# A change to a kernel

A Trainium2 kernel in raw Bass. Each change is traced through the code before it is run; then its result is given, and at the end why.

## The inputs

The reference program's inputs, by name, type and shape:

~~~text
x: float32 [50000, 256]
src: int32 [50000]
dst: int32 [50000]
edge_attr_20: float32 [50000, 20]
edge_attr_3: float32 [50000, 3]
edge_attr_64: float32 [50000, 64]
edge_weight: float32 [50000]
L0_gnn_W: float32 [256, 256]
L0_gnn_b: float32 [256]
L1_gnn_W: float32 [256, 256]
L1_gnn_a_src: float32 [8, 32]
L1_gnn_a_dst: float32 [8, 32]
L1_gnn_edge_W: float32 [256, 3]
L1_gnn_edge_b: float32 [256]
L1_gnn_bias: float32 [256]
L2_gnn_W_fc: float32 [256, 256]
L2_gnn_W_e: float32 [64, 256]
L2_gnn_attn_h: float32 [8, 32]
L2_gnn_attn_e: float32 [8, 32]
L2_gnn_attn_t: float32 [8, 32]
L2_gnn_bias: float32 [8, 32]
L3_gnn_Wf1: float32 [20, 256]
L3_gnn_bf1: float32 [256]
L3_gnn_Wf2: float32 [256, 256]
L3_gnn_bf2: float32 [256]
L3_gnn_Wu1: float32 [256, 256]
L3_gnn_bu1: float32 [256]
L3_gnn_Wu2: float32 [256, 256]
L3_gnn_bu2: float32 [256]
L3_gnn_gamma: float32 [256]
L3_gnn_beta: float32 [256]
~~~

## The kernel

This version passes the check below. Parts that the changes do not touch are left out, as marked.

~~~python
from contextlib import ExitStack
import concourse.bass as bass
from concourse import mybir
P = 128
D = 256
H = 8
HD = D // H
HW = HD + 1
VW = H * HW
SW = VW + H
TW = SW + H
DW = D + 2 * H
K = D // P
# ... lines 14 to 22 left out
def signal(stage, s):
    sems, _, dmas = stage
    return sems[s if dmas else 0]
def done(stage, i, s, back=0):
    sems, slots, dmas = stage
    if dmas:
        return sems[(s - back) % slots], (i + ((s - back) // slots + 1)) * (16 * dmas)
    return sems[0], i * slots + (s - back + 1)
# ... lines 31 to 38 left out
def build(nc, N, x, src, srcT, dst, dst_next, ew, rbfT, attr3T, attr64T, w0T, b0, w1T, w1, a1, encW, bias1,
# ... lines 40 to 49 left out
    def semaphore(name):
        return nc.alloc_semaphore(fresh(name))
    def stage_of(name, slots, dmas=0):
        return [semaphore(f"{name}{s}") for s in range(slots if dmas else 1)], slots, dmas
    def sbuf(name, shape, dt):
        return nc.sbuf_tensor(fresh(name), shape, dt)
    def psum(name, shape, dt):
        return nc.psum_tensor(fresh(name), shape, dt)
    marks = nc.alloc_semaphore("marks")
    def hold(e, sem, value):
        if isinstance(value, int) and value <= 0:
            return
        e.wait_ge(sem, value)
        if e.engine in alone:
            e.sem_inc(marks, 1)
# ... lines 65 to 68 left out
    T, S0, S = dram("T", NP, D), dram("S0", NP + P, D), dram("S", NP + P, SW)
# ... lines 70 to 74 left out
    with ExitStack() as keep:
# ... lines 76 to 83 left out
        ident, before, earlier, chain, chainT, penT = [sb(n, [P, P]) for n in ("ident", "before", "earlier", "chain", "chainT", "penT")]
# ... lines 85 to 88 left out
        b0s, b1s, b2s, bf2s = [sb(n, [P, D]) for n in ("b0s", "b1s", "b2s", "bf2s")]
# ... lines 90 to 92 left out
        def setup():
            with ExitStack() as ctx:
                def tmp(name, shape, dt=F32):
                    return ctx.enter_context(sbuf(name, shape, dt))
                def sem(name):
                    return semaphore(name)
# ... lines 99 to 117 left out
                psF = ctx.enter_context(psum("psF", [P, K, 16], F32))
                psG = ctx.enter_context(psum("psG", [P, K, 16], F32))
                psE = ctx.enter_context(psum("psE", [P, 16], F32))
                loaded, zeroed, iotas, prep, tr, folds, onehot, summed, filled, rooted, parted = [sem(n) for n in (
# ... lines 122 to 132 left out
                with nc.Block() as block:
# ... lines 134 to 164 left out
                        def link(ins):
                            n[0] += 1
                            ins.then_inc(prep, 1)
                            e.wait_ge(prep, n[0])
# ... lines 169 to 212 left out
                    def _(e):
                        e.wait_ge(prep, 12)
                        e.wait_ge(iotas, 12)
                        e.transpose(psT[:], firstf[:].to_broadcast([P, P]), ident[:]).then_inc(tr, 1)
# ... lines 217 to 273 left out
                        def link(ins):
                            n[0] += 1
                            ins.then_inc(clamped, 1)
                            e.wait_ge(clamped, n[0])
# ... lines 278 to 305 left out
        def hop_edges(hop, cleared_table):
            table = (x.rearrange("p c d -> (p c) d"), T)[hop]
            with ExitStack() as ctx:
                G, NS, LAG = 2, 4, 3
                R = C // (G * NS)
                tiles = lambda n, w, dt=F32: [ctx.enter_context(sbuf(f"{n}{s}", [P, G, w], dt)) for s in range(NS)]
                rows, sums = tiles("rows", D), tiles("sums", D)
                gathered, stored = stage_of("gathered", NS, G), stage_of("stored", NS, 1)
                weighted, summed = stage_of("weighted", NS), stage_of("summed", NS)
                steps = semaphore("steps")
                started, filled = semaphore("started"), semaphore("filled")
# ... lines 317 to 322 left out
                with nc.Block() as block:
                    @block.sync
                    def _(e):
                        def stage(i, s):
# ... lines 327 to 331 left out
                            e.dma_start(nodes(cleared_table)[:, c, :], zero[:, 0:D].rearrange("p (g d) -> p g d", g=1).to_broadcast([P, G, D])).then_inc(filled, 16)
                        def store(i, s):
                            c = bass.ds(i * (G * NS) + s * G, G)
                            hold(e, *done(summed, i, s))
                            e.dma_start(nodes(S0)[:, c, :], sums[s][:]).then_inc(signal(stored, s), 16)
# ... lines 337 to 362 left out
                    def _(e):
                        for s in range(NS):
                            ins = e.memset(sums[s][:], 0.0)
                        ins.then_inc(started, 1)
                        e.wait_ge(started, 1)
                        def add(i, s):
                            hold(e, *done(weighted, i, s))
                            hold(e, *done(stored, i, s, NS))
                            for k in range(G):
                                last = sums[s][:, k - 1, 0:D] if k else sums[(s - 1) % NS][:, G - 1, 0:D]
                                ins = e.scalar_tensor_tensor(sums[s][:, k, 0:D], last, same[:, bass.ds(i * (G * NS) + (s * G + k), 1)],
                                                             rows[s][:, k, :], ALU.mult, ALU.add)
# ... lines 375 to 377 left out
                            ins.then_inc(signal(summed, s), 1)
                            hold(e, *done(summed, i, s))
# ... lines 380 to 383 left out
                        def mask(i, s):
                            hold(e, *done(found, i, s))
                            for k in range(G):
                                c = i * (G * NS) + s * G + k
                                ins = e.scalar_tensor_tensor(picked[s][:, k, :], cols[:], src_col[:, c:c + 1], psL[s % 2][:, k, 0:C],
                                                             ALU.is_equal, ALU.mult, accum_out=dsrc[:, c:c + 1])
                            ins.then_inc(signal(masked, s), 1)
                        def multiply(i, s):
# ... lines 392 to 394 left out
                            e.tensor_tensor(factor[s][:, :, 0], dsrc[:, c], w_sb[:, c], ALU.mult)\
# ... lines 396 to 407 left out
                with nc.Block() as block:
                    own, ps = ctx.enter_context(sbuf("own", [P, D], F32)), ctx.enter_context(psum("psC", [P, D], F32))
                    fetched, cleared, carried, fixed, put, reweighed = [semaphore(n) for n in (
                        "fetched", "cleared", "carried", "fixed", "put", "reweighed")]
                    @block.vector
                    def _(e):
# ... lines 414 to 417 left out
                        if hop == 0:
                            e.scalar_tensor_tensor(w_next[:], dsrc[:], 0.5, dsrc[:], ALU.mult, ALU.mult).then_inc(reweighed, 1)
                            e.wait_ge(reweighed, 1)
                            e.scalar_tensor_tensor(w_next[:], w_next[:], 0.5, dsrc[:], ALU.add, ALU.mult).then_inc(reweighed, 1)
                            e.wait_ge(reweighed, 2)
                            e.tensor_tensor(w_next[:], w_next[:], w_sb[:], ALU.mult)
                    @block.tensor
                    def _(e):
                        e.matmul(ps[:], chain[:], sums[NS - 1][:, G - 1, 0:D], start=True, stop=True).then_inc(carried, 1)
# ... lines 427 to 434 left out
        def hop_nodes():
            with ExitStack() as ctx:
                G, NS = 2, 4
                R = C // (G * NS)
                tiles = lambda n: [ctx.enter_context(sbuf(f"{n}{s}", [P, G, D], F32)) for s in range(NS)]
                xt, st, yt = tiles("xt"), tiles("st"), tiles("yt")
                loaded, gathered, stored, mixed = stage_of("loaded", NS, 1), stage_of("gathered", NS, G), stage_of("stored", NS, 1), stage_of("mixed", NS)
                with nc.Block() as block:
# ... lines 443 to 463 left out
                    def _(e):
                        def mix(i, s):
# ... lines 466 to 468 left out
                            for k in range(G):
                                c = i * (G * NS) + s * G + k
                                ins = e.scalar_tensor_tensor(yt[s][:, k, :], st[s][:, k, :], ca[:, c:c + 1], xt[s][:, k, :], ALU.mult, ALU.add)
                            ins.then_inc(signal(mixed, s), 1)
                        unrolled(R, NS, [(mix, 0)])
        def norm_of(ctx, NS, G, z, y):
            t = lambda n, w: [ctx.enter_context(sbuf(f"{n}{s}", [P, G, w], F32)) for s in range(NS)]
# ... lines 476 to 489 left out
            def ln_root(e, i, s):
                hold(e, *done(measured, i, s))
                e.activation(sd[s][:, :, 0], mean_var[s][:, :, 1], ACT.Sqrt, bias=epsc[:]).then_inc(signal(rooted, s), 1)
            def ln_invert(e, i, s):
                hold(e, *done(rooted, i, s))
                e.reciprocal(rsd[s][:, :, 0], sd[s][:, :, 0]).then_inc(signal(recip, s), 1)
            def ln_shift(e, i, s):
                hold(e, *done(recip, i, s))
                e.scalar_tensor_tensor(shift[s][:, :, 0], mean_var[s][:, :, 0], -1.0, rsd[s][:, :, 0], ALU.mult, ALU.mult)\
                    .then_inc(signal(inverted, s), 1)
            def ln_apply(e, i, s, finished):
                hold(e, *done(inverted, i, s))
                for k in range(G):
                    ins = e.activation(y[s][:, k, :], z[s][:, k, :], ACT.Identity, bias=shift[s][:, k, :], scale=rsd[s][:, k, :])
                ins.then_inc(signal(finished, s), 1)
            return ln_stats, ln_measure, ln_root, ln_invert, ln_shift, ln_apply
        def layer_nodes(layer):
            xin = x if layer == 0 else nodes((X1, X2)[layer - 1])
            xout = nodes((X1, X2, X3)[layer])
            table = layer < 2
            with ExitStack() as ctx:
                G, NS = 2, 4
                R = C // (G * NS)
                tiles = lambda n, w: [ctx.enter_context(sbuf(f"{n}{s}", [P, G, w], F32)) for s in range(NS)]
# ... lines 514 to 526 stand in the diff
                names = "combined weighed biased mixed rectified turned copied product summed normed turnedx copiedx tabled evened".split()
# ... lines 528 to 534 stand in the diff
                ln_stats, ln_measure, ln_root, ln_invert, ln_shift, ln_apply = norm_of(ctx, NS, G, z, xo)
                with nc.Block() as block:
                    @block.sync
                    def _(e):
                        def load(i, s):
                            c = bass.ds(i * (G * NS) + s * G, G)
                            hold(e, *done(st_["mixed"], i, s, NS))
                            hold(e, *done(st_["biased"], i, s, NS))
                            e.dma_start(xt[s][:], xin[:, c, :]).then_inc(signal(loaded, s), 16)
                            if layer == 0:
# ... lines 545 to 549 left out
                        def gather(i, s):
                            hold(e, *done(st_["mixed"], i, s, NS))
                            for k in range(G):
                                c = i * (G * NS) + s * G + k
                                e.indirect_dma_start(st[s][:, k, :], None, sums_table, bass.IndirectOffsetOnAxis(ap=last_i[:, c:c + 1], axis=0))\
                                    .then_inc(signal(gathered, s), 16)
                        unrolled(R, NS, [(gather, 0)])
# ... lines 557 to 562 stand in the diff
                                .then_inc(signal(st_["biased"], s), 1)
                        if table:
                            for s in range(NS):
                                ins = e.memset(tt[s][:, :, 0:VW].rearrange("p g (h w) -> p g h w", h=H)[:, :, :, HD:HW], 1.0)
                            ins.then_inc(ones, 1)
                        def combine(i, s):
                            hold(e, *done(gathered, i, s))
                            if layer == 0:
                                hold(e, *done(loaded, i, s))
                                for k in range(G):
                                    ins = e.scalar_tensor_tensor(yt[s][:, k, :], yt[s][:, k, :], cb[:, bass.ds(i * (G * NS) + (s * G + k), 1)],
# ... lines 574 to 584 stand in the diff
                                for k in range(G):
                                    ins = e.scalar_tensor_tensor(yt[s][:, k, :], yt[s][:, k, :], dinv[:, bass.ds(i * (G * NS) + (s * G + k), 1)],
                                                                 xt[s][:, k, :], ALU.mult, ALU.add)
# ... lines 588 to 597 stand in the diff
                                hold(e, *done(st_["normed"], i, s, NS))
# ... lines 599 to 606 stand in the diff
                                  + ([(invert_weights, 0)] if layer else [])
                                  + [(lambda i, s: ln_stats(e, i, s, st_["summed"]), ADD), (lambda i, s: ln_shift(e, i, s), APPLY),
                                     (mix, 0), (lambda i, s: ln_measure(e, i, s), ADD)])
                    @block.scalar
                    def _(e):
                        def rectify(i, s):
                            hold(e, *done(st_["mixed"], i, s))
                            e.activation(yt[s][:], yt[s][:], ACT.Relu, scale=0.5).then_inc(signal(st_["rectified"], s), 1)
# ... lines 615 to 618 left out
                        def copy_turned_x(i, s):
                            hold(e, *done(st_["turnedx"], i, s))
                            hold(e, *done(st_["tabled"], i, s, NS))
                            e.copy(xT[s][:].rearrange("p g d -> p (g d)"), psX[s % 2][:]).then_inc(signal(st_["copiedx"], s), 1)
                        def tabled_rows(i, s):
                            hold(e, *done(st_["tabled"], i, s))
                            hold(e, *done(stored_t, i, s, NS))
                            for k in range(G):
                                e.copy(tt[s][:, k, 0:VW].rearrange("p (h w) -> p h w", h=H)[:, :, 0:HD],
                                       psV[k][:, 0:D].rearrange("p (h d) -> p h d", h=H))
                                ins = e.copy(tt[s][:, k, VW:TW], psV[k][:, D:DW])
                            ins.then_inc(signal(st_["evened"], s), 1)
                        def apply(i, s):
# ... lines 632 to 634 left out
                            ln_apply(e, i, s, st_["normed"])
                        def store(i, s):
                            c = bass.ds(i * (G * NS) + s * G, G)
                            hold(e, *done(st_["normed"], i, s))
                            e.dma_start(xout[:, c, :], xo[s][:]).then_inc(signal(stored, s), 16)
                        def store_table(i, s):
                            c = bass.ds(i * (G * NS) + s * G, G)
                            hold(e, *done(st_["evened"], i, s))
                            if layer == 0:
# ... lines 644 to 647 left out
                        stages = [(rectify, 0), (copy_turned, TURN)] if layer == 0 else []
                        stages += [(lambda i, s: ln_root(e, i, s), ADD), (apply, APPLY), (store, APPLY + 1)]
                        if table:
                            stages += [(copy_turned_x, TURNX), (tabled_rows, TABLE), (store_table, TABLE + 1)]
                            e.wait_ge(ones, 1)
# ... lines 653 to 656 left out
                    def _(e):
# ... lines 658 to 662 left out
                        def turn_r(i, s):
                            hold(e, *done(st_["rectified"], i, s))
                            hold(e, *done(st_["copied"], i, s, 2))
                            turn(i, s, yt[s], psR[s % 2], st_["turned"])
                        def product(i, s):
                            hold(e, *done(st_["copied"], i, s))
                            hold(e, *done(st_["summed"], i, s, 2))
# ... lines 670 to 674 left out
                        def turn_x(i, s):
                            hold(e, *done(st_["normed"], i, s))
                            hold(e, *done(st_["copiedx"], i, s, 2))
                            turn(i, s, xo[s], psX[s % 2], st_["turnedx"])
# ... lines 679 to 686 left out
                        stages = [(turn_r, TURN), (product, PRODUCT)] if layer == 0 else []
# ... lines 688 to 691 left out
        def attention_edges(layer):
            with ExitStack() as ctx:
                G, NS, LAG = 2, 4, 3
                R = C // (G * NS)
                tiles = lambda n, w, dt=F32, p=P: [ctx.enter_context(sbuf(f"{n}{s}", [p, G, w], dt)) for s in range(NS)]
                table, dtable = (T1, T1) if layer == 1 else (T2, ET)
                W, WD = table.shape[1], dtable.shape[1]
                rows, rowsd, sums = tiles("rows", W), tiles("rowsd", WD), tiles("sums", SW)
# ... lines 700 to 706 stand in the diff
                encoded, rectified, scored, exped, summed = (stage_of(n, NS) for n in ("encoded", "rectified", "scored", "exped", "summed"))
                steps, bsteps, started = [semaphore(n) for n in ("steps", "bsteps", "started")]
                heads = lambda a: a.rearrange("p (h w) -> p h w", h=H)
                with nc.Block() as block:
                    @block.sync
                    def _(e):
                        e.wait_ge(started, 1)
                        edge_attr = attr3T if layer == 1 else attr64T
# ... lines 715 to 718 left out
                        def store(i, s):
                            c = bass.ds(i * (G * NS) + s * G, G)
                            hold(e, *done(summed, i, s))
                            e.dma_start(nodes(S)[:, c, :], sums[s][:]).then_inc(signal(stored, s), 16)
# ... lines 723 to 726 left out
                    def _(e):
                        def gather(i, s):
                            hold(e, *done(summed, i, s, NS))
                            for k in range(G):
                                c = i * (G * NS) + s * G + k
                                e.indirect_dma_start(rowsd[s][:, k, :], None, dtable, bass.IndirectOffsetOnAxis(ap=dst_i[:, c:c + 1], axis=0))\
                                    .then_inc(signal(gathered, s), 16)
                                e.indirect_dma_start(rows[s][:, k, :], None, table, bass.IndirectOffsetOnAxis(ap=src_i[:, c:c + 1], axis=0))\
                                    .then_inc(signal(gathered, s), 16)
                        unrolled(R, NS, [(gather, 0)])
                    @block.tensor
                    def _(e):
# ... lines 739 to 748 stand in the diff
                        unrolled(R, NS, [(encode, 0)])
                    @block.scalar
# ... lines 751 to 762 stand in the diff
                        for s in range(NS):
                            ins = e.memset(sums[s][:], 0.0)
                            if layer == 1:
                                ins = e.memset(attr[s][:], 1.0)
                        ins.then_inc(started, 1)
                        e.wait_ge(started, 1)
                        SC = 8 if layer == 1 else 6
                        def score(i, s):
                            n = [0]
                            def link(ins):
                                n[0] += 1
                                ins.then_inc(steps, 1)
                                e.wait_ge(steps, i * (NS * SC) + (s * SC + n[0]))
                            hold(e, *done(gathered, i, s))
                            hold(e, *done(stored, i, s, NS))
                            hold(e, *done(summed, i, s, NS))
                            hold(e, *done(exped, i, s, NS))
                            if layer == 1:
# ... lines 781 to 787 stand in the diff
                            else:
                                hold(e, *done(encoded, i, s))
                                link(e.tensor_tensor(dot[s][:], rows[s][:, :, VW:SW], rowsd[s][:], ALU.add))
                                link(e.tensor_tensor(dot[s][:], dot[s][:], psE[s % 2][:, 0:G * H].rearrange("p (g h) -> p g h", g=G), ALU.add))
                            link(e.scalar_tensor_tensor(lg[s][:], dot[s][:], 0.2, dot[s][:], ALU.mult, ALU.max))
                            for k in range(G):
                                pc = pen[:, bass.ds(i * (G * NS) + (s * G + k), 1)]
                                last = sums[s][:, k - 1, VW:SW] if k else sums[(s - 1) % NS][:, G - 1, VW:SW]
                                e.tensor_scalar(mp[s][:, k, :], last, pc, None, ALU.add)
                                link(e.scalar_tensor_tensor(sums[s][:, k, VW:SW], last, pc, lg[s][:, k, :], ALU.add, ALU.max))
                            link(e.tensor_tensor(diff[s][:, :, 0:H], mp[s][:], sums[s][:, :, VW:SW], ALU.subtract))
                            e.tensor_tensor(diff[s][:, :, H:2 * H], lg[s][:], sums[s][:, :, VW:SW], ALU.subtract).then_inc(signal(scored, s), 1)
                            assert n[0] == SC
                        def add(i, s):
                            hold(e, *done(exped, i, s))
                            wide = lambda a: a.rearrange("p g (h w) -> p g h w", w=1).to_broadcast([P, G, H, HW])
                            v = rows[s][:, :, 0:VW].rearrange("p g (h w) -> p g h w", h=H)
                            e.tensor_tensor(v, v, wide(ex[s][:, :, H:2 * H]), ALU.mult)
                            B = 2 * G - 1
                            n = 0
                            for k in range(G):
# ... lines 809 to 817 stand in the diff
                                    e.wait_ge(bsteps, i * (NS * B) + (s * B + n))
                            ins.then_inc(signal(summed, s), 1)
                            hold(e, *done(summed, i, s))
                        unrolled(R, NS, [(score, 0), (add, 1)])
                with nc.Block() as block:
                    end = sums[NS - 1][:, G - 1, :]
                    t = lambda n, sh: ctx.enter_context(sbuf(n, sh, F32))
                    own, mall, eT, mc, mn, r, dm = (t("own", [P, SW]), t("mall", [P, H, P]), t("eT", [P, H, P]), t("mc", [P, H]),
                                                    t("mn", [P, H]), t("r", [P, H]), t("dm", [P, H]))
                    psM = ctx.enter_context(psum("psM", [P, H, P], F32))
                    psC = ctx.enter_context(psum("psC", [P, 512], F32))
                    fetched, cleared, turned, fx, exd, put = [semaphore(n) for n in (
# ... lines 830 to 839 left out
                    def _(e):
                        for h in range(H):
                            mm = e.transpose(psM[:, h, :], end[:, VW + h:VW + h + 1].to_broadcast([P, P]), ident[:])
# ... lines 843 to 852 left out
                    def _(e):
                        e.wait_ge(fx, 5)
                        e.activation(mall[:], mall[:], ACT.Exp).then_inc(exd, 1)
                        e.activation(r[:], dm[:], ACT.Exp).then_inc(exd, 1)
                    @block.vector
                    def _(e):
                        n = [0]
                        def link(ins):
                            n[0] += 1
                            ins.then_inc(fx, 1)
                            e.wait_ge(fx, n[0])
                        e.memset(own[:], 0.0).then_inc(cleared, 1)
                        e.wait_ge(turned, 1)
                        link(e.tensor_tensor(mall[:], psM[:], penT[:].rearrange("p (h q) -> p h q", h=1).to_broadcast([P, H, P]), ALU.add))
                        link(e.tensor_reduce(mc[:], mall[:], AX, ALU.max))
                        e.wait_ge(fetched, 16)
                        link(e.tensor_tensor(mn[:], mc[:], own[:, VW:SW], ALU.max))
                        link(e.tensor_tensor(dm[:], own[:, VW:SW], mn[:], ALU.subtract))
                        link(e.tensor_tensor(mall[:], mall[:], mn[:].rearrange("p (h q) -> p h q", q=1).to_broadcast([P, H, P]), ALU.subtract))
# ... lines 872 to 874 left out
                        link(e.tensor_tensor(heads(own[:, 0:VW]), heads(own[:, 0:VW]), r[:].rearrange("p (h w) -> p h w", w=1).to_broadcast([P, H, HW]), ALU.mult))
                        e.wait_ge(turned, 3)
                        link(e.tensor_tensor(own[:, 0:VW], own[:, 0:VW], psC[:, 0:VW], ALU.add))
                        link(e.tensor_copy(own[:, VW:SW], mn[:]))
        def filter_edges():
            with ExitStack() as ctx:
                G, NS, LAG = 2, 4, 3
                R = C // (G * NS)
                tiles = lambda n, w, dt=F32, p=P: [ctx.enter_context(sbuf(f"{n}{s}", [p, G, w], dt)) for s in range(NS)]
                NG = rbfT.shape[0]
                rbf = tiles("rbf", P, F32, NG)
                rows, comb, eq, low = tiles("rows", D), tiles("comb", D), tiles("eq", P), tiles("low", P)
                hid = [ctx.enter_context(sbuf(f"hid{s}", [P, K, G * P], F32)) for s in range(NS)]
                fl = tiles("fl", D)
                sc, cnt, ai = tiles("sc", 1), tiles("cnt", 1), tiles("ai", 1, I32)
                bank = lambda n: ctx.enter_context(psum(n, [P, 512], F32))
                psH, psI, psF, psM = [[bank(f"{n}{j}") for j in range(2)] for n in ("psH", "psI", "psF", "psM")]
                gathered, added, attred = stage_of("gathered", NS, G), stage_of("added", NS, G), stage_of("attred", NS, 1)
                stages = [stage_of(n, NS) for n in (
                    "columned", "hidden", "sourced", "active", "filtered", "compared", "message", "joined", "copied")]
                columned, hidden, sourced, active, filtered, compared, message, joined, copied = stages
                steps, msteps = [semaphore(n) for n in ("steps", "msteps")]
                with nc.Block() as block:
# ... lines 898 to 905 left out
                    def _(e):
                        def gather(i, s):
                            hold(e, *done(message, i, s, NS))
                            for k in range(G):
                                c = i * (G * NS) + s * G + k
                                e.indirect_dma_start(rows[s][:, k, :], None, X3, bass.IndirectOffsetOnAxis(ap=dst_i[:, c:c + 1], axis=0))\
# ... lines 912 to 922 left out
                    def _(e):
                        def hide(i, s):
# ... lines 925 to 932 left out
                            for k in range(G):
                                mm = e.transpose(psI[s % 2][:, k * P:(k + 1) * P], sc[s][:, k, :].to_broadcast([P, P]), ident[:])
                            mm.then_inc(signal(sourced, s), 1)
                        def filt(i, s):
                            hold(e, *done(active, i, s))
                            hold(e, *done(message, i, s, 2))
                            for k in range(G):
                                for m in range(K):
                                    mm = e.matmul(psF[s % 2][:, k * D:(k + 1) * D], hid[s][:, m, k * P:(k + 1) * P], wf2s[:, m, :],
                                                  start=m == 0, stop=m == K - 1)
                            mm.then_inc(signal(filtered, s), 1)
                        def join(i, s):
                            hold(e, *done(message, i, s))
                            hold(e, *done(compared, i, s))
                            hold(e, *done(copied, i, s, 2))
                            for k in range(G):
                                mm = e.matmul(psM[s % 2][:, k * D:(k + 1) * D], eq[s][:, k, :], fl[s][:, k, :], start=True, stop=True)
                            mm.then_inc(signal(joined, s), 1)
                        unrolled(R, NS, [(hide, 0), (filt, 1), (join, 2)])
                    @block.scalar
                    def _(e):
# ... lines 954 to 956 left out
                        def activate(i, s):
                            hold(e, *done(hidden, i, s))
                            hold(e, *done(message, i, s, NS))
                            for m in range(K):
                                ins = e.activation(hid[s][:, m, :], psH[s % 2][:, m * G * P:(m + 1) * G * P], ACT.Silu, bias=bf1s[:, m:m + 1])
# ... lines 962 to 968 left out
                    def _(e):
                        def compare(i, s):
# ... lines 971 to 973 left out
                            for k in range(G):
# ... lines 975 to 977 left out
                                e.scalar_tensor_tensor(low[s][:, k, :], turned_k, src_f[:, c], earlier[:], ALU.is_equal, ALU.mult,
# ... lines 979 to 982 left out
                            e.wait_ge(steps, i * (NS * base) + (s * base + G + 1))
                            c = bass.ds(i * (G * NS) + s * G, G)
                            e.tensor_tensor(cnt[s][:, :, 0], cnt[s][:, :, 0], srcmt[:, c], ALU.mult).then_inc(steps, 1)
                            e.wait_ge(steps, i * (NS * base) + (s * base + G + 2))
                            e.tensor_scalar(ai[s][:], cnt[s][:], trash[:], None, ALU.add).then_inc(signal(compared, s), 1)
                        def multiply(i, s):
# ... lines 989 to 998 stand in the diff
                G, NS = 2, 4
                R = C // (G * NS)
                t = lambda n: [ctx.enter_context(sbuf(f"{n}{s}", [P, K, G * P], F32)) for s in range(NS)]
                agg, more = [[ctx.enter_context(sbuf(f"{n}{s}", [P, G, D], F32)) for s in range(NS)] for n in ("agg", "more")]
                aT, hid, ht = t("aT"), t("hid"), t("ht")
                psA, psH, psO = [[ctx.enter_context(psum(f"{n}{j}", [P, K, G * P], F32)) for j in range(2)] for n in ("psA", "psH", "psO")]
                loaded, stored = stage_of("loaded", NS, 2), stage_of("stored", NS, 1)
                stages = [stage_of(n, NS) for n in ("summed", "turned", "copied", "hidden", "active", "updated", "biased", "measured")]
                summed, turned, copied, hidden, active, updated, biased, measured = stages
                with nc.Block() as block:
                    @block.sync
                    def _(e):
                        def load(i, s):
# ... lines 1012 to 1014 left out
                            e.dma_start(more[s][:], nodes(A[1])[:, c, :]).then_inc(signal(loaded, s), 16)
# ... lines 1016 to 1022 left out
                    def _(e):
                        def turn(i, s):
                            hold(e, *done(summed, i, s))
# ... lines 1026 to 1045 left out
                    def _(e):
                        def activate(i, s):
                            hold(e, *done(hidden, i, s))
                            hold(e, *done(updated, i, s, NS))
                            for m in range(K):
                                ins = e.activation(hid[s][:, m, :], psH[s % 2][:, m, :], ACT.Silu, bias=bu1s[:, m:m + 1])
                            ins.then_inc(signal(active, s), 1)
                        def bias(i, s):
# ... lines 1054 to 1056 left out
                            for m in range(K):
                                ins = e.activation(ht[s][:, m, :], psO[s % 2][:, m, :], ACT.Identity, bias=bu2s[:, m:m + 1])
                            ins.then_inc(signal(biased, s), 1)
                        unrolled(R, NS, [(activate, 1), (bias, 2)])
                    @block.vector
                    def _(e):
                        def add(i, s):
                            hold(e, *done(loaded, i, s))
                            e.tensor_tensor(agg[s][:], agg[s][:], more[s][:], ALU.add).then_inc(signal(summed, s), 1)
# ... lines 1066 to 1078 left out
        def finish_nodes():
            with ExitStack() as ctx:
                G, NS = 2, 4
                R = C // (G * NS)
                mv, sd, scale, shift = [ctx.enter_context(sbuf(n, [P, K, w], F32)) for n, w in (("bmv", 2), ("bsd", 1), ("scale", 1), ("shift", 1))]
                ht = [ctx.enter_context(sbuf(f"ht{s}", [P, K, G * P], F32)) for s in range(NS)]
                xt, z, xo = [[ctx.enter_context(sbuf(f"{n}{s}", [P, G, D], F32)) for s in range(NS)] for n in ("xt", "z", "xo")]
                ps = [ctx.enter_context(psum(f"psN{j}", [P, G, D], F32)) for j in range(NS)]
                loaded, stored = stage_of("loaded", NS, 2), stage_of("stored", NS, 1)
                stages = [stage_of(n, NS) for n in ("normed", "turned", "summed", "finished")]
                normed, turned, summed, finished = stages
                ln_stats, ln_measure, ln_root, ln_invert, ln_shift, ln_apply = norm_of(ctx, NS, G, z, xo)
                agged, rooted, scaled = [semaphore(n) for n in ("agged", "brooted", "scaled")]
                with nc.Block() as block:
                    @block.sync
                    def _(e):
                        def load(i, s):
                            hold(e, *done(turned, i, s, NS))
                            e.dma_start(ht[s][:], HT[:, :, bass.ds(i * (G * NS * P) + s * (G * P), G * P)]).then_inc(signal(loaded, s), 16)
                            hold(e, *done(summed, i, s, NS))
# ... lines 1099 to 1101 left out
                    def _(e):
                        def turn(i, s):
                            hold(e, *done(normed, i, s))
                            hold(e, *done(summed, i, s, NS))
# ... lines 1106 to 1111 left out
                    def _(e):
                        e.wait_ge(agged, 1)
                        e.activation(sd[:, :, 0], mv[:, :, 1], ACT.Sqrt, bias=epsc[:]).then_inc(rooted, 1)
                        e.wait_ge(scaled, 4)
                        def batch_norm(i, s):
                            hold(e, *done(loaded, i, s))
                            for m in range(K):
                                ins = e.activation(ht[s][:, m, :], ht[s][:, m, :], ACT.Identity, bias=shift[:, m, :], scale=scale[:, m, :])
                            ins.then_inc(signal(normed, s), 1)
# ... lines 1121 to 1130 left out
                    def _(e):
# ... lines 1132 to 1135 left out
                        e.reciprocal(sd[:], sd[:]).then_inc(scaled, 1)
                        e.wait_ge(scaled, 1)
                        e.tensor_tensor(scale[:, :, 0], sd[:, :, 0], gms[:], ALU.mult).then_inc(scaled, 1)
                        e.wait_ge(scaled, 2)
                        e.tensor_tensor(shift[:, :, 0], scale[:, :, 0], mv[:, :, 0], ALU.mult).then_inc(scaled, 1)
                        e.wait_ge(scaled, 3)
                        e.tensor_tensor(shift[:, :, 0], bts[:], shift[:, :, 0], ALU.subtract).then_inc(scaled, 1)
                        def add(i, s):
                            hold(e, *done(turned, i, s))
                            hold(e, *done(finished, i, s, NS))
                            e.scalar_tensor_tensor(z[s][:], xt[s][:], 2.0, ps[s][:], ALU.mult, ALU.add).then_inc(signal(summed, s), 1)
                        unrolled(R, NS, [(add, 2), (lambda i, s: ln_invert(e, i, s), 3), (lambda i, s: ln_stats(e, i, s, summed), 2),
# ... lines 1148 to 1195 left out
~~~

## The check

Each version is built for the chip and then run in the instruction-level simulator with its race detector on. The run must end, and the outputs must be finite and agree with the reference within bounds. A version can fail by a data race, a semaphore race, a deadlock, NaN or inf, wrong values, a read of memory that it has not written, or a refusal by the build. The simulator fills memory that was never written with NaN and refuses most reads of bytes that still belong to an earlier tile. The race detector takes semaphore waits and drains, with what follows from them, as order. Queue order serves between TensorE's matmuls and transposes, except in the row-tile case below; on another engine it does not order a compute instruction's write after an earlier compute instruction's read, whatever the distance. It also counts as data races, when nothing orders them, two engines on one PSUM bank and 32-partition quadrant, reads included; two matmuls from different row tiles of one tiling mode into one bank and quadrant; and two Pool instructions in which different Q7 cores both read or both write the same 16 partitions, the cores being counted from each operand's start partition. A wait on an engine's compute instruction covers its earlier compute instructions. Most reads of SBUF or PSUM bytes last written under another tensor's name are refused, padding included.

## Change 1, to the kernel above

~~~diff
--- before.py
+++ after.py
@@ -514,13 +514,15 @@
                 sums_table = S if layer else S0
                 xt, st, xb, z, xo = tiles("xt", D), tiles("st", sums_table.shape[1]), tiles("xb", D), tiles("z", D), tiles("xo", D)
                 yt, rT = (tiles("yt", D), tiles("rT", D)) if layer == 0 else (None, None)
-                den = tiles("den", H) if layer else None
                 xT, tt = (tiles("xT", D), tiles("tt", TW)) if table else (None, None)
                 bank = lambda n, w: ctx.enter_context(psum(n, [P, w], F32))
                 psR = [bank(f"psR{j}", G * D) for j in range(2)] if layer == 0 else None
                 psZ = [bank(f"psZ{j}", G * D) for j in range(2)] if layer == 0 else None
                 psX = [bank(f"psX{j}", G * D) for j in range(2)] if table else None
                 psV = [bank(f"psV{j}", 512) for j in range(2)] if table else None
+                if layer:
+                    psBias, psDen, psMix = bank("psBias", D), bank("psDen", NS * G * H), [bank(f"psMix{j}", G * D) for j in range(2)]
+                    den = [psDen[:, s * G * H:(s + 1) * G * H].rearrange("p (g h) -> p g h", g=G) for s in range(NS)]
                 weights = (w1s, w2s, None)[layer]
                 NL = 2 if layer == 0 else 1
                 gathered = stage_of("gathered", NS, G)
@@ -528,7 +530,7 @@
                 st_ = {n: stage_of(n, NS) for n in names}
                 loaded, stored = stage_of("loaded", NS, NL), stage_of("stored", NS, 1)
                 stored_t = stage_of("stored_t", NS, 1 + layer % 2)
-                ones = semaphore("ones")
+                ones, spread_bias = semaphore("ones"), semaphore("spread_bias")
                 TURN, PRODUCT, ADD = 1, 2, 3 if layer == 0 else 1
                 APPLY = ADD + 1
                 TURNX, TABLE = APPLY + 1, APPLY + 2
@@ -557,6 +559,10 @@
                     @block.vector
                     def _(e):
                         bias = (b0s, b1s, b2s)[layer]
+                        if layer:
+                            e.tensor_copy(psBias[:], bias[:]).then_inc(spread_bias, 1)
+                            e.wait_ge(spread_bias, 1)
+                            bias = psBias
                         def add_bias(i, s):
                             hold(e, *done(loaded, i, s))
                             e.tensor_tensor(xb[s][:], xt[s][:], bias[:].rearrange("p (g d) -> p g d", g=1).to_broadcast([P, G, D]), ALU.add)\
@@ -574,11 +580,11 @@
                                                                  st[s][:, k, 0:D], ALU.mult, ALU.add)
                             else:
                                 v = st[s][:, :, 0:VW].rearrange("p g (h w) -> p g h w", h=H)
-                                ins = e.tensor_scalar(den[s][:], v[:, :, :, HD], 1e-10, None, ALU.max)
+                                ins = e.tensor_scalar(den[s], v[:, :, :, HD], 1e-10, None, ALU.max)
                             ins.then_inc(signal(st_["combined"], s), 1)
                         def invert_weights(i, s):
                             hold(e, *done(st_["combined"], i, s))
-                            e.reciprocal(den[s][:], den[s][:]).then_inc(signal(st_["weighed"], s), 1)
+                            e.reciprocal(den[s], den[s]).then_inc(signal(st_["weighed"], s), 1)
                         def mix(i, s):
                             if layer == 0:
                                 hold(e, *done(st_["combined"], i, s))
@@ -588,10 +594,10 @@
                                 ins.then_inc(signal(st_["mixed"], s), 1)
                                 return
                             hold(e, *done(st_["weighed"], i, s))
-                            hold(e, *done(st_["normed"], i, s, NS))
+                            hold(e, *done(st_["summed"], i, s, 2))
                             v = st[s][:, :, 0:VW].rearrange("p g (h w) -> p g h w", h=H)
-                            e.tensor_tensor(z[s][:].rearrange("p g (h d) -> p g h d", h=H), v[:, :, :, 0:HD],
-                                            den[s][:].rearrange("p g (h w) -> p g h w", w=1).to_broadcast([P, G, H, HD]), ALU.mult)\
+                            e.tensor_tensor(psMix[s % 2][:].rearrange("p (g h d) -> p g h d", g=G, h=H), v[:, :, :, 0:HD],
+                                            den[s].rearrange("p g (h w) -> p g h w", w=1).to_broadcast([P, G, H, HD]), ALU.mult)\
                                 .then_inc(signal(st_["mixed"], s), 1)
                         def add(i, s):
                             if layer == 0:
@@ -599,8 +605,9 @@
                                 hold(e, *done(st_["product"], i, s))
                                 more = psZ[s % 2][:].rearrange("p (g d) -> p g d", g=G)
                             else:
+                                hold(e, *done(st_["normed"], i, s, NS))
                                 hold(e, *done(st_["mixed"], i, s))
-                                more = z[s][:]
+                                more = psMix[s % 2][:].rearrange("p (g d) -> p g d", g=G)
                             hold(e, *done(st_["biased"], i, s))
                             e.tensor_tensor(z[s][:], more, xb[s][:], ALU.add).then_inc(signal(st_["summed"], s), 1)
                         unrolled(R, NS, [(combine, 0), (add_bias, 0), (add, ADD), (lambda i, s: ln_invert(e, i, s), APPLY)]
@@ -700,7 +707,10 @@
                 KA = 4 if layer == 1 else attr64T.shape[0]
                 attr = tiles("attr", P, F32, KA)
                 enc = tiles("enc", D) if layer == 1 else None
-                lg, dot, mp, diff, ex = tiles("lg", H), tiles("dot", H), tiles("mp", H), tiles("diff", 2 * H), tiles("ex", 2 * H)
+                lg, dot, mp, diff = tiles("lg", H), tiles("dot", H), tiles("mp", H), tiles("diff", 2 * H)
+                psX = ctx.enter_context(psum("psX", [P, NS, G, 2 * H], F32))
+                ex = [psX[:, s, :, :] for s in range(NS)]
+                psD = [ctx.enter_context(psum(f"psD{j}", [P, VW], F32)) for j in range(2)]
                 EW = D if layer == 1 else H
                 psE = [ctx.enter_context(psum(f"psE{j}", [P, 512], F32)) for j in range(2)]
                 gathered, stored, attred = stage_of("gathered", NS, 2 * G), stage_of("stored", NS, 1), stage_of("attred", NS, 1)
@@ -739,10 +749,7 @@
                         weights = encs if layer == 1 else fes
                         def encode(i, s):
                             hold(e, *done(attred, i, s))
-                            if layer == 1:
-                                hold(e, *done(rectified, i, s, 2))
-                            else:
-                                hold(e, *done(scored, i, s, 2))
+                            hold(e, *done(scored, i, s, 2))
                             for k in range(G):
                                 mm = e.matmul(psE[s % 2][:, k * EW:(k + 1) * EW], attr[s][:, k, :], weights[:], start=True, stop=True)
                             mm.then_inc(signal(encoded, s), 1)
@@ -751,12 +758,11 @@
                     def _(e):
                         def rectify(i, s):
                             hold(e, *done(encoded, i, s))
-                            hold(e, *done(scored, i, s, NS))
-                            e.activation(enc[s][:].rearrange("p g d -> p (g d)"), psE[s % 2][:], ACT.Relu).then_inc(signal(rectified, s), 1)
+                            e.activation(psE[s % 2][:], psE[s % 2][:], ACT.Relu).then_inc(signal(rectified, s), 1)
                         def exponentials(i, s):
                             hold(e, *done(scored, i, s))
                             hold(e, *done(summed, i, s, NS))
-                            e.activation(ex[s][:], diff[s][:], ACT.Exp).then_inc(signal(exped, s), 1)
+                            e.activation(ex[s], diff[s][:], ACT.Exp).then_inc(signal(exped, s), 1)
                         unrolled(R, NS, ([(rectify, 0)] if layer == 1 else []) + [(exponentials, 0)])
                     @block.vector
                     def _(e):
@@ -781,7 +787,8 @@
                                 hd = rowsd[s][:, :, 0:VW].rearrange("p g (h w) -> p g h w", h=H)[:, :, :, 0:HD]
                                 e4 = enc[s][:].rearrange("p g (h d) -> p g h d", h=H)
                                 hold(e, *done(rectified, i, s))
-                                link(e.tensor_tensor(e4, e4, hd, ALU.mult))
+                                r4 = psE[s % 2][:].rearrange("p (g h d) -> p g h d", g=G, h=H)
+                                link(e.tensor_tensor(e4, r4, hd, ALU.mult))
                                 link(e.tensor_reduce(dot[s][:], e4, AX, ALU.add))
                                 link(e.tensor_tensor(dot[s][:], dot[s][:], rows[s][:, :, VW:SW], ALU.add))
                                 link(e.tensor_tensor(dot[s][:], dot[s][:], rowsd[s][:, :, SW:TW], ALU.add))
@@ -809,9 +816,9 @@
                                 last = sums[s][:, k - 1, 0:VW] if k else sums[(s - 1) % NS][:, G - 1, 0:VW]
                                 r = ex[s][:, k, 0:H].rearrange("p (h w) -> p h w", w=1).to_broadcast([P, H, HW])
                                 n += 1
-                                e.tensor_tensor(heads(sums[s][:, k, 0:VW]), heads(last), r, ALU.mult).then_inc(bsteps, 1)
+                                e.tensor_tensor(heads(psD[k][:]), heads(last), r, ALU.mult).then_inc(bsteps, 1)
                                 e.wait_ge(bsteps, i * (NS * B) + (s * B + n))
-                                ins = e.tensor_tensor(sums[s][:, k, 0:VW], sums[s][:, k, 0:VW], rows[s][:, k, 0:VW], ALU.add)
+                                ins = e.tensor_tensor(sums[s][:, k, 0:VW], psD[k][:], rows[s][:, k, 0:VW], ALU.add)
                                 if k < G - 1:
                                     n += 1
                                     ins.then_inc(bsteps, 1)
@@ -989,10 +996,10 @@
                             hold(e, *done(filtered, i, s))
                             hold(e, *done(joined, i, s, NS))
                             hold(e, *done(gathered, i, s))
-                            e.tensor_tensor(fl[s][:], psF[s % 2][:].rearrange("p (g d) -> p g d", g=G),
-                                            bf2s[:].rearrange("p (g d) -> p g d", g=1).to_broadcast([P, G, D]), ALU.add).then_inc(msteps, 1)
+                            filt = psF[s % 2][:].rearrange("p (g d) -> p g d", g=G)
+                            e.tensor_tensor(filt, filt, bf2s[:].rearrange("p (g d) -> p g d", g=1).to_broadcast([P, G, D]), ALU.add).then_inc(msteps, 1)
                             e.wait_ge(msteps, i * NS + (s + 1))
-                            e.tensor_tensor(fl[s][:], fl[s][:], rows[s][:], ALU.mult).then_inc(signal(message, s), 1)
+                            e.tensor_tensor(fl[s][:], filt, rows[s][:], ALU.mult).then_inc(signal(message, s), 1)
                         unrolled(R, NS, [(compare, 0), (multiply, 1)])
         def update_nodes():
             with ExitStack() as ctx:
~~~

### Trace

1. Hunks in order.
- layer_nodes: SBUF `den` goes; for layers 1 and 2 PSUM `psBias` [128,256], `psDen` [128,64], two `psMix` [128,512]; `den[s]` is 16 columns of `psDen`.
- New semaphore `spread_bias`; VectorE copies `bias` into `psBias`.
- combine and invert_weights use `den[s]`.
- mix writes `psMix[s % 2]` from `st` and `den[s]`; its `normed` wait moves to add, replaced by `summed` back 2.
- add reads `psMix[s % 2]`.
- attention_edges: `ex` becomes four slices of one PSUM tensor `psX` [128,4,2,16]; two `psD` [128,264].
- encode always waits on `scored` back 2.
- rectify runs in place on `psE[s % 2]` and loses `scored` back NS.
- exponentials writes `ex[s]`; score reads `psE` as `r4`; add goes through `psD[k]`.
- filter_edges multiply adds the bias in place in `psF[s % 2]`.

2. PSUM space, 8 banks of 2048 bytes a partition. layer_nodes, layer 1: `psX` 2, `psV` 2, `psMix` 2, each 2048 bytes, 12288 together; `psBias` 1024; `psDen` 256. Sum 13568 of 16384 bytes, or 8 banks if each tensor takes a whole bank. Layer 2 has no table: 4 banks. attention_edges: `psX` 4·2·16·4 = 512 bytes, `psD` 2 × 1056, `psE` 2 × 2048, then `psM` 4096 and `psC` 2048 in the same `ctx`. Sum 12864 bytes; by whole banks 1+2+2+2+1 = 8. Both readings fit. How the allocator aligns these tensors is not printed.

3. Operand legality. The Trainium skill, "PSUM — Partial Sum Buffer", states that VectorE and ScalarE write 4-byte types to PSUM and that a VectorE instruction takes at most one tensor input from PSUM. All new tensors are F32. add_bias: `xt` SBUF, `psBias` PSUM. mix: `v` SBUF, `den[s]` PSUM. add: `psMix`, `xb`. score: `r4`, `hd`. Attention add: `v` with `ex`; `last` with `r`; `psD[k]` with `rows`. multiply: `filt` with `bf2s`, then `filt` with `rows`. One PSUM input each; no Pool or DMA operand moved.

4. layer_nodes, layers 1 and 2. `psBias`, `psDen` and `psMix` are touched by VectorE alone in the printed lines. `psBias` is written, then `e.wait_ge(spread_bias, 1)`, then read. Is the rewrite of `den[s]` ordered after the previous mix's read? combine holds `gathered`, and gather holds `mixed` back NS, which closes it. `psMix`: mix for item n holds `summed` back 2; n=0 gives −1 and n=1 gives 0, both skipped; n=2 waits for 1, the add of item 0 that read `psMix[0]`; n=5 (i=1, s=1) waits for 4+0 = 4. With ADD = 1, add(n−2) is traced a tick before mix(n), so the value is reachable. `z[s]` is now first written by add, behind `normed` back NS. This part holds.

5. `psE` in attention, layer 1. TensorE writes both halves (k·256, 512 columns), ScalarE rectifies in place after `encoded`, VectorE reads after `rectified`. encode(n) waits for `scored` ≥ n−1, the last instruction of score(n−2), which follows the linked `r4` read, which follows rectify(n−2). For n=2 the value is 1. The removed `scored` back NS wait guarded `enc[s]`, which only VectorE now writes; the earlier read by `tensor_reduce` is linked on `steps`. The number of links is unchanged: 4 + 1 + 2 + 1 = 8 = SC. Cycle check: rectify(n) needs encode(n), which needs score(n−2), which needs rectify(n−2) and `exped` back NS, all earlier. No cycle. The relu overwrite does not disturb accumulation, since each matmul has `start=True`.

6. `psD[k]`. Written by the first `tensor_tensor`, then `e.wait_ge(bsteps, ...)`, then read. The next item's write to `psD[0]` follows the `bsteps` wait on that read; for `psD[1]` the closing `hold(e, *done(summed, i, s))` orders it. All 264 columns are written before the read. If `psD` shared a bank with `psX`, ScalarE would also meet these accesses; placement is not printed.

7. `ex` in `psX`. The tensor is 512 bytes a partition, slot s at bytes 128·s to 128·s+127, over all 128 partitions. Four slots in 512 bytes cannot lie in four 2048-byte banks: the span crosses at most one boundary, so neighbouring slots share a bank on every quadrant. ScalarE writes `ex[s]`, VectorE reads it in add. The Trainium skill, "PSUM — Partial Sum Buffer", states that two engines on one bank and quadrant collide even at disjoint columns, and says to guard by bank, not by address. Question: is exponentials(n) ordered against add(n−1)?

8. The waits. exponentials(n): `hold(e, *done(scored, i, s))` and `hold(e, *done(summed, i, s, NS))`. With n = 4i+s these are `scored` ≥ n+1 and `summed` ≥ n−3. add(n): `hold(e, *done(exped, i, s))`, `exped` ≥ n+1. The body of `unrolled` is left out; the stage list is `[(score, 0), (add, 1)]`, so score(n) and add(n−1) share a tick, score listed first. The carried maximum `sums[...][VW:SW]` is written in score itself, so score(n) does not need add(n−1).
- n=0: exp(0) writes bytes 0–127 after `scored` ≥ 1; add(0) waits on `exped` ≥ 1. Ordered.
- n=1: VectorE runs score(1), raising `scored` to 2, then add(0), which reads bytes 0–127 after `exped` ≥ 1. ScalarE's exp(1) needs `scored` ≥ 2 and `summed` ≥ −2 (skipped), and writes bytes 128–255. exp(1) has no wait on add(0); add(0) waits only for exp(0). Same bank, unordered.
- n=6 (i=1, s=2): exp(6) needs `summed` ≥ 3, only add(2); add(5) reads slot 1 while exp(6) writes slot 2. Unordered again.
- Last item: exp(4R−1) writes slot 3 against add(4R−2) reading slot 2, the same pattern.

9. Could another wait on ScalarE close it? In layer 1 the tick has rectify before exponentials; rectify(n) waits on `encoded`, hence `scored` ≥ n−1, which reaches score(n−2) only. That is earlier than add(n−1). In layer 2 there is no rectify. One caveat: if `unrolled` traced the lagged stage first in a tick, add(n−1) would precede score(n), and `scored` ≥ n+1 would cover it. The layer_nodes list tests this: `(mix, 0)` holds `weighed`, raised by `(invert_weights, 0)` listed earlier, and `(add, ADD)` is placed by hand between lag-0 stages, which points to list order within a tick. With add first the lag of 1 would also buy no overlap of exp with VectorE work. List order is the reading taken, and under it the pair is open.

10. filter_edges. multiply holds `filtered`, writes `psF[s % 2]` in place, waits on `msteps`, reads it and raises `message`. filt(n) holds `message` back 2, which covers the in-place write and the read of item n−2. Each `psF` is a full 512-column tensor. `start=m == 0` resets the bits on each half before accumulating. `fl[s]` is written behind `joined` back NS as before. Closed.

11. Weighing. Space fits at 8 of 8 banks at worst, so a refusal is possible only through allocator behaviour that is not printed. Steps 4, 5, 6 and 10 close. Steps 7 to 9 leave ScalarE's write of `ex[1]` and VectorE's read of `ex[0]` in one PSUM bank without order, from the second item of the first attention_edges call, on every schedule as the detector counts order. The forecast is a data race by PSUM bank conflict on `psX`.

Verdict before the run: it fails with a data race (chance of passing: 9 in 100).

### Result

The version failed with a data race.

~~~text
PsumBankConflict: PSUM bank conflict (core 0): Activation WRITE(psX_1) and the earlier DVE READ(psX_1) both use PSUM bank 0, partitions 0-31, and nothing orders them: the earlier instruction is DVE instruction #5217 and engine Activation is only synchronized with DVE instructions through #5215.
Prior Instruction I-48906 : DVE TensorTensor out=[dt.float32@psD0_1_set:[[264, 128], [1, 264]]] in=[dt.float32@sums3_3_set+272:[[544, 128], [1, 264]], dt.float32@psX_1_set:[[128, 128], [1, 8], [0, 33]]] op=AluOpType.mult  update:S[bsteps_1]++1
Current Instruction I-47302 : ACT Activation out=[dt.float32@psX_1_set+32:[[128, 128], [1, 32]]] in=[dt.float32@diff1_1_set:[[32, 128], [1, 32]], 0, 1, 0] func=ActivationFunctionType.Exp  update:S[exped0_1]++1
~~~

## Trying a fix

Step 8 found this at n=1: Activation's write at `psX_1_set+32` is exp(1); DVE #5217 is add(0)'s `psD0` multiply reading slot 0, and ScalarE is ordered only through #5215. Exponentials(n) must wait for add(n-1), so `summed` back NS becomes back 1.

~~~diff
--- before.py
+++ after.py
@@ -762,5 +762,5 @@
                         def exponentials(i, s):
                             hold(e, *done(scored, i, s))
-                            hold(e, *done(summed, i, s, NS))
+                            hold(e, *done(summed, i, s, 1))
                             e.activation(ex[s], diff[s][:], ACT.Exp).then_inc(signal(exped, s), 1)
                         unrolled(R, NS, ([(rectify, 0)] if layer == 1 else []) + [(exponentials, 0)])
~~~

Exponentials(n) now waits for `summed` at least n, so every read of `psX` by add(n-1) is past; add(n) already waits on `exped`. VectorE reaches add(n-1) after score(n) without needing exp(n), so no cycle appears. Space is unchanged, and `psD` sharing that bank would be covered too. The remaining risk is a second fault in left-out lines or in the other rewritten stages, which recount as ordered. Chance of passing: 88 in 100.

The patched version passed the check.

The run confirms that `summed` back 1 removes the conflict and that the new wait does not deadlock; the patched version was not run on a chip. The patch cures the fault: the message puts slots 0 and 1 in bank 0, and two such slots need this order. It gives up the overlap of exp(n) with add(n−1) and keeps every other line of the change. The forecast's order of score(n) before add(n−1) rests on the left-out `unrolled`. The printed lines show no second place to mend.

## Why change 1 failed

The rule is in the check and in the Trainium skill, "PSUM — Partial Sum Buffer": two engines on one bank and quadrant collide even at disjoint columns. In the passing kernel each `ex[s]` was its own SBUF tile, so `summed` back NS was enough: it guarded the reuse of that slot, and neighbouring slots shared nothing.

A chip would be harmed: for a write and a read that overlap in time, that page reports error 1004 and wrong data for the reader, while a write that collided only with a read landed intact; not run on a chip.

The trace in hindsight. The forecast was right. Steps 7 and 8 decided it, and their n=1 line is the pair that the message names. Steps 8 and 9 rested on the left-out `unrolled`; the message settles that doubt, since with add(0) placed before score(1) the `scored` wait would have covered the slot 0 read. Step 7 said too much of neighbouring slots: a bank boundary that fell between two slots would part that pair. The message places slots 0 and 1 in one bank, so the forecast is not touched. Step 2 rested on unprinted allocator alignment; the build accepted the space. Step 6's doubt about `psD` sharing a bank with `psX` is not answered by the message; the patched wait covers that case for ScalarE too. No second fault was named, and the lines closed in steps 4, 5, 6 and 10 stand unchanged in the patched version.

To carry over. When per-slot SBUF tiles that one engine writes and another reads become slices of a single PSUM tensor, work out which slots share a 2 KiB bank and a 32-partition quadrant, and check that any two accesses to them by different engines are ordered, reads included, not only the accesses to one slot.
